# A change to a kernel

A Trainium2 kernel in Tile for eight cores. Each change is traced through the code before it is run; then its result is given, and at the end why.

## The inputs

From the reference program:

~~~python
kernel_name = 'mk_seq_preln_d1_jaxref_r4_95ad8f'
~~~

The reference program's inputs, by name, type and shape, before any split over the cores:

~~~text
L0_attn_hidden_states: bfloat16 [1, 2048, 512]
L0_attn_Wq: bfloat16 [512, 512]
L0_attn_Wk: bfloat16 [512, 512]
L0_attn_Wv: bfloat16 [512, 512]
L0_attn_Wb: bfloat16 [512, 8]
L0_attn_conv_q: bfloat16 [512, 4]
L0_attn_conv_k: bfloat16 [512, 4]
L0_attn_conv_v: bfloat16 [512, 4]
L0_attn_norm_w: bfloat16 [64]
L0_attn_Wo: bfloat16 [512, 512]
L0_ffn_gate_w: bfloat16 [16, 512]
L0_ffn_expert_up_w: bfloat16 [16, 704, 512]
L0_ffn_expert_down_w: bfloat16 [16, 512, 352]
L0_ffn_shared_up_w: bfloat16 [1408, 512]
L0_ffn_shared_down_w: bfloat16 [512, 704]
~~~

## The kernel

This version passes the check below.

~~~python
from concourse import mybir
import concourse.bass as bass
AF = mybir.ActivationFunctionType
OP = mybir.AluOpType
AX = mybir.AxisListType
BF = mybir.dt.bfloat16
F32 = mybir.dt.float32
I32 = mybir.dt.int32
G8 = [list(range(8))]
ALL = ("core_a", "core_b", "hbm")
CAP = 96
ROUNDS = (256 + CAP - 1) // CAP
def input_shard_spec():
    return {
        "L0_attn_hidden_states": (None, ALL, None),
        "L0_attn_conv_q": (ALL, None),
        "L0_attn_conv_k": (ALL, None),
        "L0_attn_conv_v": (ALL, None),
        "L0_ffn_expert_up_w": (ALL, None, None),
        "L0_ffn_expert_down_w": (ALL, None, None),
        "L0_ffn_shared_down_w": (None, ALL),
    }
def kernel(tc, ins, outs):
    nc = tc.nc
    x_d = ins["L0_attn_hidden_states"]
    out_d = outs[0]
    pid = nc.sync.partition_id()
    nosync = mybir.DependencyInfo(mybir.DependencyClass.NoSync, mybir.DependencyReason.DATA)
    cp = tc.sbuf_pool(name="const", bufs=1)
    with cp as cp, tc.sbuf_pool(name="keep", bufs=1) as kp, tc.psum_pool(name="psum", bufs=8) as pp:
        def ps(shape, dt=F32):
            return pp.tile(shape, dt, name="ps", tag="ps")
        flip = [0]
        def evac(out, in_):
            flip[0] ^= 1
            if flip[0]:
                return nc.scalar.copy(out, in_)
            return nc.vector.tensor_copy(out, in_)
        def after(inst, *earlier):
            for e in earlier:
                tc.add_manual_dep(inst.ins, e.ins.name, nosync, reason="issue order")
            return inst
        def warm(n, rhs):
            pd = ps([128, 512])
            for _ in range(n):
                nc.tensor.matmul(pd[:], onesb[:], rhs, start=True, stop=True)
        def exchange(pairs, stream, **kw):
            outs_ = [o for o, _, _ in pairs]
            with tc.collective(replica_groups=G8, shared_outs=outs_, sems=len(pairs), stream=stream) as cc:
                for sem, (o, i, pat) in zip(cc.sems, pairs):
                    kind = "rearrange" if "S" in pat.split("->")[0] else "repeat"
                    n = cc.remote_dma_broadcast_einops(o, i, remote_sem=sem, **{kind: pat})
                    cc.wait_inc(sem, n, acquire=[o])
        onesb = cp.tile([128, 128], BF, name="onesb")
        nc.gpsimd.memset(onesb[:], 1.0)
        ident = cp.tile([128, 128], BF, name="ident")
        nc.gpsimd.affine_select(
            out=ident[:], in_=onesb[:], compare_op=OP.is_equal, fill=0.0, base=0, pattern=[[-1, 128]], channel_multiplier=1
        )
        zer = cp.tile([128, 512], BF, name="zer")
        nc.vector.memset(zer[:], 0.0)
        nc.scalar.preload_act_table_set("natural_log_exp_and_others")
        eps5 = cp.tile([128, 1], F32, name="eps5")
        nc.gpsimd.memset(eps5[:], 1e-5)
        epso = cp.tile([128, 1], F32, name="epso")
        nc.gpsimd.memset(epso[:], 0.04096e-6)
        mlow = cp.tile([128, 128], BF, name="mlow")
        nc.gpsimd.memset(mlow[:], -1.0)
        nc.gpsimd.affine_select(
            out=mlow[:], in_=mlow[:], compare_op=OP.is_gt, fill=0.0, base=0, pattern=[[-1, 128]], channel_multiplier=1
        )
        mup = cp.tile([128, 128], BF, name="mup")
        nc.gpsimd.affine_select(
            out=mup[:], in_=onesb[:], compare_op=OP.is_ge, fill=0.0, base=0, pattern=[[1, 128]], channel_multiplier=-1
        )
        mupx = cp.tile([128, 128], BF, name="mupx")
        nc.gpsimd.affine_select(
            out=mupx[:], in_=onesb[:], compare_op=OP.is_gt, fill=0.0, base=0, pattern=[[1, 128]], channel_multiplier=-1
        )
        bones = cp.tile([128, 128], BF, name="bones")
        nc.gpsimd.memset(bones[:], 0.0)
        nc.gpsimd.memset(bones[0:64, 0:64], 1.0)
        nc.gpsimd.memset(bones[64:128, 64:128], 1.0)
        iota = cp.tile([128, CAP], F32, name="iota")
        nc.gpsimd.iota(iota[:], pattern=[[1, CAP]], base=1, channel_multiplier=0, allow_small_or_imprecise_dtypes=True)
        iotab = cp.tile([128, CAP], BF, name="iotab")
        nc.gpsimd.tensor_copy(iotab[:], iota[:])
        def newton_rsqrt(pool, y, v, shape):
            ti = pool.tile(shape, I32, name="nwt_i")
            t = pool.tile(shape, F32, name="nwt_t")
            nc.vector.tensor_scalar(ti[:], v.bitcast(I32), 1, None, OP.arith_shift_right)
            nc.vector.tensor_scalar(y.bitcast(I32), ti[:], -1, 0x5F3759DF, OP.mult, OP.add)
            for _ in range(3):
                nc.vector.scalar_tensor_tensor(t[:], y, -0.5, y, OP.mult, OP.mult)
                nc.vector.tensor_tensor(t[:], t[:], v, OP.mult)
                nc.vector.scalar_tensor_tensor(y, t[:], 1.5, y, OP.add, OP.mult)
        def exp_rsqrt(pool, y, v, shape, add, nm):
            t = pool.tile(shape, F32, name="lnt" + nm)
            nc.scalar.activation(t[:], v, AF.Ln, bias=add)
            return nc.scalar.activation(y, t[:], AF.Exp, scale=-0.5)
        def layernorm(pool, dst, src, nm):
            st = pool.tile([128, 2, 6], F32, name="st" + nm)
            mv = pool.tile([128, 2, 2], F32, name="mv" + nm)
            rs = pool.tile([128, 2, 2], F32, name="rs" + nm)
            for t in range(2):
                nc.vector.bn_stats(st[:, t, :], src[:, t, :])
                nc.vector.bn_aggr(mv[:, t, :], st[:, t, :])
            exp_rsqrt(pool, rs[:, :, 0], mv[:, :, 1], [128, 2], eps5[:], nm)
            nc.vector.scalar_tensor_tensor(rs[:, :, 1], mv[:, :, 0], -1.0, rs[:, :, 0], OP.mult, OP.mult)
            for t in range(2):
                nc.vector.tensor_scalar(dst[:, t, :], src[:, t, :], rs[:, t, 0:1], rs[:, t, 1:2], OP.mult, OP.add)
        def transpose_x(dst, src):
            for k2 in range(2):
                pt = ps([128, 2, 256], BF)
                for k in range(2):
                    for t in range(2):
                        kc = k2 * 2 + k
                        nc.tensor.transpose(
                            pt[:, k, t * 128 : t * 128 + 128], src[:, t, kc * 128 : kc * 128 + 128], ident[:]
                        )
                evac(dst[:, k2 * 2 : k2 * 2 + 2, :], pt[:])
        x_s = kp.tile([128, 2, 512], BF, name="x_s")
        wo = kp.tile([128, 8, 512], BF, name="wo")
        upT = kp.tile([128, 4, 2, 704], BF, name="upT")
        dnT = kp.tile([128, 2, 3, 512], BF, name="dnT")
        suT = kp.tile([128, 4, 2, 88], BF, name="suT")
        sdT = kp.tile([88, 512], BF, name="sdT")
        gT = kp.tile([128, 4, 16], BF, name="gT")
        suA = kp.tile([128, 8, 4, 2, 88], BF, name="suA")
        sdA = kp.tile([88, 8, 512], BF, name="sdA")
        kv = kp.tile([128, 8, 256], BF, name="kv")
        q = kp.tile([64, 8, 256], BF, name="q")
        beta = kp.tile([128, 8, 2], F32, name="beta")
        nwf = kp.tile([128, 1], F32, name="nwf")
        dkv = kp.tile([128, 4, 128], BF, name="dkv")
        dq = kp.tile([64, 4, 64], BF, name="dq")
        o_s = kp.tile([128, 8, 128], BF, name="o_s")
        o_r = kp.tile([128, 8, 128], BF, name="o_r")
        rows = [(0, 128), (128, 128), (256, 96), (352, 128), (480, 128), (608, 96)]
        with tc.sbuf_pool(name="raw", bufs=1) as rp:
            nc.sync.dma_start(out=x_s[:], in_=x_d[0].rearrange("(t p) d -> p t d", p=128))
            wk = rp.tile([128, 4, 512], BF, name="wk")
            wv = rp.tile([128, 4, 512], BF, name="wv")
            wq = rp.tile([128, 4, 512], BF, name="wq")
            wb = rp.tile([128, 4, 8], BF, name="wb")
            nc.scalar.dma_start(out=wk[:], in_=ins["L0_attn_Wk"][:, :].rearrange("(k p) c -> p k c", p=128))
            nc.sync.dma_start(out=wv[:], in_=ins["L0_attn_Wv"][:, :].rearrange("(k p) c -> p k c", p=128))
            nc.scalar.dma_start(out=wq[:], in_=ins["L0_attn_Wq"][:, :].rearrange("(k p) c -> p k c", p=128))
            nc.sync.dma_start(out=wb[:], in_=ins["L0_attn_Wb"][:, :].rearrange("(k p) c -> p k c", p=128))
            cvb = rp.tile([128, 2, 4], BF, name="cvb")
            nc.sync.dma_start(out=cvb[0:64, 0, :], in_=ins["L0_attn_conv_k"][:, :])
            nc.sync.dma_start(out=cvb[64:128, 0, :], in_=ins["L0_attn_conv_v"][:, :])
            nc.sync.dma_start(out=cvb[0:64, 1, :], in_=ins["L0_attn_conv_q"][:, :])
            gw = rp.tile([16, 512], BF, name="gw")
            nc.sync.dma_start(out=gw[:], in_=ins["L0_ffn_gate_w"][:, :])
            su_r = rp.tile([88, 2, 512], BF, name="su_r")
            sd_r = rp.tile([128, 4, 88], BF, name="sd_r")
            for i in range(2):
                nc.sync.dma_start(out=su_r[:, i, :], in_=ins["L0_ffn_shared_up_w"][bass.ds(pid * 88 + i * 704, 88), :])
            nc.sync.dma_start(out=sd_r[:], in_=ins["L0_ffn_shared_down_w"][:, :].rearrange("(c p) i -> p c i", p=128))
            up_r = rp.tile([128, 2, 6, 512], BF, name="up_r")
            dn_r = rp.tile([128, 2, 4, 352], BF, name="dn_r")
            for e in range(2):
                upw = ins["L0_ffn_expert_up_w"][e]
                for i, gu in ((0, 0), (3, 352)):
                    nc.sync.dma_start(
                        out=up_r[:, e, i : i + 2, :], in_=upw[gu : gu + 256, :].rearrange("(c p) d -> p c d", p=128)
                    )
                    nc.sync.dma_start(out=up_r[0:96, e, i + 2, :], in_=upw[gu + 256 : gu + 352, :])
                nc.sync.dma_start(
                    out=dn_r[:, e, :, :], in_=ins["L0_ffn_expert_down_w"][e].rearrange("(c p) i -> p c i", p=128)
                )
            nwb = rp.tile([128, 1], BF, name="nwb")
            for b in range(2):
                nc.sync.dma_start(
                    out=nwb[b * 64 : b * 64 + 64, :], in_=ins["L0_attn_norm_w"][:].rearrange("(p o) -> p o", o=1)
                )
            warm(16, zer[:])
            xn = rp.tile([128, 2, 512], BF, name="xn")
            layernorm(rp, xn, x_s, "a")
            xnT = rp.tile([128, 4, 256], BF, name="xnT")
            transpose_x(xnT, xn)
            wkv = rp.tile([128, 4, 8, 2, 64], BF, name="wkv")
            nc.vector.tensor_copy(wkv[:, :, :, 0, :], wk[:].rearrange("p k (h d) -> p k h d", d=64))
            nc.vector.tensor_copy(wkv[:, :, :, 1, :], wv[:].rearrange("p k (h d) -> p k h d", d=64))
            kv_s = rp.tile([128, 8, 256], BF, name="kv_s")
            q_s = rp.tile([64, 8, 256], BF, name="q_s")
            b_s = rp.tile([128, 8, 2], F32, name="b_s")
            pb = ps([128, 2, 8])
            for t in range(2):
                for kc in range(4):
                    nc.tensor.matmul(
                        pb[:, t, :], xnT[:, kc, t * 128 : t * 128 + 128], wb[:, kc, :], start=kc == 0, stop=kc == 3
                    )
            bt = rp.tile([128, 8, 2], F32, name="bt")
            i_bt = nc.scalar.activation(bt[:], pb[:].rearrange("p t h -> p h t"), AF.Exp, scale=-1.0)
            after(nc.scalar.preload_act_table_set("silu_and_others"), i_bt)
            nc.vector.tensor_scalar(bt[:], bt[:], 1.0, None, OP.add)
            nc.vector.reciprocal(b_s[:], bt[:])
            for h2 in range(4):
                p1 = ps([128, 2, 256])
                for i in range(2):
                    h = h2 * 2 + i
                    for kc in range(4):
                        nc.tensor.matmul(
                            p1[:, i, :],
                            wkv[:, kc, h, :, :].rearrange("p i d -> p (i d)"),
                            xnT[:, kc, :],
                            start=kc == 0,
                            stop=kc == 3,
                        )
                evac(kv_s[:, h2 * 2 : h2 * 2 + 2, :], p1[:])
            for h2 in range(4):
                p1 = ps([64, 2, 256])
                for i in range(2):
                    h = h2 * 2 + i
                    for kc in range(4):
                        i_pq = nc.tensor.matmul(
                            p1[:, i, :], wq[:, kc, h * 64 : h * 64 + 64], xnT[:, kc, :], start=kc == 0, stop=kc == 3
                        )
                evac(q_s[:, h2 * 2 : h2 * 2 + 2, :], p1[:])
            pat = "R p S f -> S p R f"
            exchange([(kv[:], kv_s[:], pat), (q[:], q_s[:], pat), (beta[:], b_s[:], pat)], "attn")
            cvf = rp.tile([128, 2, 4], F32, name="cvf")
            nc.vector.tensor_copy(cvf[:, 0, :], cvb[:, 0, :])
            nc.vector.tensor_copy(cvf[0:64, 1, :], cvb[0:64, 1, :])
            for i in range(4):
                nc.vector.tensor_scalar(dkv[:, i, :], ident[:], cvf[:, 0, i : i + 1], None, OP.mult)
                nc.vector.tensor_scalar(dq[:, i, :], ident[0:64, 0:64], cvf[0:64, 1, i : i + 1], None, OP.mult)
            for i in range(2):
                pt = ps([128, 4, 88], BF)
                for kc in range(4):
                    after(nc.tensor.transpose(pt[:, kc, :], su_r[:, i, kc * 128 : kc * 128 + 128], ident[0:88, 0:88]), i_pq)
                evac(suT[:, :, i, :], pt[:])
            pt = ps([88, 512], BF)
            for j in range(4):
                after(nc.tensor.transpose(pt[:, j * 128 : j * 128 + 128], sd_r[:, j, :], ident[:]), i_pq)
            evac(sdT[:], pt[:])
            exchange(
                [
                    (
                        suA[:].rearrange("p r k g i -> p r (k g i)"),
                        suT[:].rearrange("p k g i -> p (k g i)"),
                        "R p f -> S p R f",
                    ),
                    (sdA[:], sdT[:], "R p f -> S p R f"),
                ],
                "shared",
            )
            pt = ps([128, 4, 16], BF)
            for kc in range(4):
                after(nc.tensor.transpose(pt[:, kc, :], gw[:, kc * 128 : kc * 128 + 128], ident[0:16, 0:16]), i_pq)
            evac(gT[:], pt[:])
            for e in range(2):
                for i, (r0, rn) in enumerate(rows):
                    pt = ps([128, 4, 128], BF)
                    for kc in range(4):
                        after(nc.tensor.transpose(
                            pt[:, kc, 0:rn], up_r[0:rn, e, i, kc * 128 : kc * 128 + 128], ident[0:rn, 0:rn]
                        ), i_pq)
                    evac(upT[:, :, e, r0 : r0 + rn], pt[:, :, 0:rn])
                for c in range(3):
                    rn = rows[c][1]
                    pt = ps([128, 512], BF)
                    for j in range(4):
                        after(nc.tensor.transpose(
                            pt[0:rn, j * 128 : j * 128 + 128], dn_r[:, e, j, c * 128 : c * 128 + rn], ident[:]
                        ), i_pq)
                    evac(dnT[0:rn, e, c, :], pt[0:rn, :])
            nc.vector.tensor_scalar(nwf[:], nwb[:], 8.0, None, OP.mult)
        kvf = kv[:].rearrange("p r f -> p (r f)")
        qf = q[:].rearrange("p r f -> p (r f)")
        bet = beta[:].rearrange("p r t -> p (r t)")
        with tc.sbuf_pool(name="delta", bufs=1, reuse_waits="tile") as dp:
            for b in range(2):
                nc.sync.dma_start(
                    out=wo[b * 64 : b * 64 + 64, :, :], in_=ins["L0_attn_Wo"][:, :].rearrange("(h v) c -> v h c", v=64)
                )
            Sall = dp.tile([64, 17, 64], BF, name="Sall")
            T = [dict() for _ in range(4)]
            def tl(g, nm, shape, dt=BF, bufs=1):
                T[g][nm] = t = dp.tile(shape, dt, name=f"{nm}{g}", bufs=bufs)
                return t
            def st_conv(g):
                t0 = g * 512
                kvc = tl(g, "kvc", [128, 512])
                qc = tl(g, "qc", [64, 512])
                for src, dg, dst, M in ((kvf, dkv, kvc, 128), (qf, dq, qc, 64)):
                    pc = ps([M, 512])
                    for i in (3, 2, 1, 0):
                        s = 3 - i
                        lo = s if g == 0 else 0
                        nc.tensor.matmul(
                            pc[:, lo:512], dg[:, i, :], src[:, t0 + lo - s : t0 + 512 - s], start=i == 3, stop=i == 0
                        )
                    T[g]["silu"] = nc.scalar.activation(dst[:], pc[:], AF.Silu)
            def st_scal(g):
                kvc, qc = T[g]["kvc"], T[g]["qc"]
                ksq = tl(g, "ksq", [64, 512])
                nc.vector.tensor_tensor(ksq[:], kvc[0:64, :], kvc[0:64, :], OP.mult)
                pss = ps([128, 4])
                for j in range(4):
                    nc.tensor.matmul(
                        pss[:, j : j + 1], ksq[:, j * 128 : j * 128 + 128], onesb[0:64, 0:1], start=True, stop=True
                    )
                sc = tl(g, "sc", [128, 4, 4], F32)
                nc.vector.tensor_scalar(sc[:, 0, :], pss[:], 1e-6, None, OP.add)
                newton_rsqrt(dp, sc[:, 1, :], sc[:, 0, :], [128, 4])
                nc.vector.tensor_tensor(sc[:, 2, :], sc[:, 1, :], bet[:, g * 4 : g * 4 + 4], OP.mult)
                nc.vector.tensor_tensor(sc[:, 3, :], sc[:, 2, :], sc[:, 1, :], OP.mult)
                nmask = tl(g, "nmask", [128, 4, 128])
                for j in range(4):
                    nc.vector.tensor_scalar(nmask[:, j, :], mlow[:], sc[:, 3, j : j + 1], None, OP.mult)
            def st_g(g):
                kvc, qc, sc = T[g]["kvc"], T[g]["qc"], T[g]["sc"]
                pg = ps([128, 4, 128])
                pm = ps([128, 4, 128])
                for j in range(4):
                    sl = slice(j * 128, j * 128 + 128)
                    nc.tensor.matmul(pg[:, j, :], kvc[0:64, sl], kvc[0:64, sl], start=True, stop=True)
                for j in range(4):
                    sl = slice(j * 128, j * 128 + 128)
                    nc.tensor.matmul(pm[:, j, :], kvc[0:64, sl], qc[:, sl], start=True, stop=True)
                P = tl(g, "P", [128, 4, 128], bufs=2)
                MT = tl(g, "MT", [128, 4, 128])
                nc.vector.tensor_tensor(P[:], pg[:], T[g]["nmask"][:], OP.mult)
                nc.vector.tensor_tensor(MT[:], pm[:], mup[:].unsqueeze(1).broadcast_to([128, 4, 128]), OP.mult)
            def st_tr(g):
                kvc, sc = T[g]["kvc"], T[g]["sc"]
                eb = sc[:, 2, :].unsqueeze(2).broadcast_to([128, 4, 64])
                db = sc[:, 3, :].unsqueeze(2).broadcast_to([128, 4, 64])
                pk = ps([128, 4, 128], BF)
                for j in range(4):
                    nc.tensor.transpose(pk[:, j, :], kvc[:, j * 128 : j * 128 + 128], ident[:])
                kvt = tl(g, "kvt", [128, 4, 128])
                RV = tl(g, "RV", [128, 4, 128])
                nc.scalar.copy(kvt[:], pk[:])
                nc.gpsimd.tensor_tensor(RV[:, :, 0:64], kvt[:, :, 64:128], eb, OP.mult)
                nc.gpsimd.tensor_tensor(RV[:, :, 64:128], kvt[:, :, 0:64], db, OP.mult)
            def st_qse(g):
                qse = tl(g, "qse", [128, 2, 128])
                qc4 = T[g]["qc"][:].rearrange("p (r b t) -> p r b t", r=2, b=2)
                for b in range(2):
                    nc.scalar.activation(
                        qse[b * 64 : b * 64 + 64, :, :], qc4[:, :, b, :], AF.Square, scale=float(0.04096**0.5)
                    )
            def st_nt(g):
                P = T[g]["P"]
                PT = tl(g, "PT", [128, 4, 128], bufs=2)
                TT = tl(g, "TT", [128, 4, 128], bufs=2)
                pn = ps([128, 4, 128], BF)
                for j in range(4):
                    nc.tensor.transpose(pn[:, j, :], P[:, j, :], ident[:])
                nc.scalar.copy(PT[:], pn[:])
                nc.vector.tensor_tensor(TT[:], PT[:], ident[:].unsqueeze(1).broadcast_to([128, 4, 128]), OP.add)
            def st_sq(lv):
                def f(g):
                    P, PT = T[g]["P"], T[g]["PT"]
                    P2 = tl(g, "P", [128, 4, 128], bufs=2)
                    pa = ps([128, 4, 128])
                    for j in range(4):
                        nc.tensor.matmul(pa[:, j, :], PT[:, j, :], P[:, j, :], start=True, stop=True)
                    nc.scalar.copy(P2[:], pa[:])
                    if lv < 6:
                        PT2 = tl(g, "PT", [128, 4, 128], bufs=2)
                        pa = ps([128, 4, 128])
                        for j in range(4):
                            nc.tensor.matmul(pa[:, j, :], P[:, j, :], PT[:, j, :], start=True, stop=True)
                        if lv % 2:
                            nc.scalar.copy(PT2[:], pa[:])
                        else:
                            nc.vector.tensor_copy(PT2[:], pa[:])
                return f
            def st_tt(lv):
                def f(g):
                    P, TT = T[g]["P"], T[g]["TT"]
                    TT2 = tl(g, "TT", [128, 4, 128], bufs=2)
                    pa = ps([128, 4, 128])
                    for j in range(4):
                        nc.tensor.matmul(pa[:, j, :], P[:, j, :], TT[:, j, :], start=True, stop=True)
                    nc.vector.tensor_tensor(TT2[:], pa[:], TT[:], OP.add)
                return f
            def st_u(g):
                TT, RV = T[g]["TT"], T[g]["RV"]
                UW = tl(g, "UW", [128, 4, 128])
                pu = ps([128, 4, 128])
                for j in range(4):
                    nc.tensor.matmul(pu[:, j, :], TT[:, j, :], RV[:, j, :], start=True, stop=True)
                nc.scalar.copy(UW[:], pu[:])
            def st_ab(g):
                UW, kvt, MT, qc = T[g]["UW"], T[g]["kvt"], T[g]["MT"], T[g]["qc"]
                pab = ps([64, 4, 2, 64])
                for j in range(4):
                    nc.tensor.matmul(pab[:, j, 0, :], UW[:, j, 64:128], kvt[:, j, 0:64], start=True, stop=True)
                    nc.tensor.matmul(pab[:, j, 1, :], kvt[:, j, 0:64], UW[:, j, 0:64], start=True, stop=True)
                AT = tl(g, "AT", [64, 4, 64])
                Bn = tl(g, "Bn", [64, 4, 64], F32)
                nc.vector.tensor_tensor(
                    AT[:], ident[0:64, 0:64].unsqueeze(1).broadcast_to([64, 4, 64]), pab[:, :, 0, :], OP.subtract
                )
                nc.scalar.copy(Bn[:], pab[:, :, 1, :])
                pqt = ps([64, 4, 128])
                for j in range(4):
                    nc.tensor.matmul(pqt[:, j, :], UW[:, j, 64:128], MT[:, j, :], start=True, stop=True)
                Qt = tl(g, "Qt", [64, 4, 128])
                nc.vector.tensor_tensor(Qt[:], qc[:].rearrange("p (j t) -> p j t", j=4), pqt[:], OP.subtract)
            def st_chain(g):
                AT, Bn = T[g]["AT"], T[g]["Bn"]
                for j in range(4):
                    n = g * 4 + j
                    if n == 0:
                        nc.vector.tensor_copy(Sall[:, 1, :], Bn[:, 0, :])
                    elif n < 15:
                        pS = ps([64, 64])
                        nc.tensor.matmul(pS[:], AT[:, j, :], Sall[:, n, :], start=True, stop=True)
                        nc.vector.tensor_tensor(Sall[:, n + 1, :], pS[:], Bn[:, j, :], OP.add)
            def st_o(g):
                UW, MT, Qt, qse = T[g]["UW"], T[g]["MT"], T[g]["Qt"], T[g]["qse"]
                po = ps([128, 2, 128])
                for j in range(4):
                    n = g * 4 + j
                    o = po[(j % 2) * 64 : (j % 2) * 64 + 64, j // 2, :]
                    nc.tensor.matmul(o, UW[:, j, 0:64], MT[:, j, :], start=True, stop=n == 0)
                    if n > 0:
                        nc.tensor.matmul(o, Sall[:, n, :], Qt[:, j, :], start=False, stop=True)
                if g == 0:
                    after(nc.scalar.preload_act_table_set("natural_log_exp_and_others"), T[3]["silu"])
                osq = tl(g, "osq", [128, 2, 128])
                nc.scalar.activation(osq[:], po[:], AF.Square)
                pn2 = ps([128, 2, 128])
                nc.tensor.matmul(pn2[:], bones[:], qse[:], start=True, stop=False)
                nc.tensor.matmul(pn2[:], bones[:], osq[:], start=False, stop=True)
                osc = tl(g, "osc", [128, 2, 128], F32)
                exp_rsqrt(dp, osc[:], pn2[:], [128, 2, 128], epso[:], f"o{g}")
                nc.vector.tensor_tensor(o_s[:, g * 2 : g * 2 + 2, :], po[:], osc[:], OP.mult)
            stages = [st_conv, st_scal, st_g, st_nt, st_tr]
            for lv in range(1, 7):
                stages += [st_sq(lv), st_tt(lv)]
            stages += [st_u, st_qse, st_ab, st_chain, st_o]
            SKEW = 2
            for step in range(len(stages) + 3 * SKEW):
                for g in range(4):
                    s = step - SKEW * g
                    if 0 <= s < len(stages):
                        stages[s](g)
            exchange([(o_r[:], o_s[:], pat)], "attn")
            nc.gpsimd.tensor_scalar(wo[:, 0:4, :], wo[:, 0:4, :], nwf[:], None, OP.mult)
            nc.gpsimd.tensor_scalar(wo[:, 4:8, :], wo[:, 4:8, :], nwf[:], None, OP.mult)
            warm(12, o_s[:, 4:8, :].rearrange("p r t -> p (r t)"))
        with tc.sbuf_pool(name="moe", bufs=1, reuse_waits="tile") as mp, tc.sbuf_pool(
            name="moew", bufs=3, reuse_waits="tile"
        ) as wp:
            x1 = mp.tile([128, 2, 512], F32, name="x1")
            for b in range(2):
                pw = ps([128, 512])
                for h in range(8):
                    nc.tensor.matmul(
                        pw[:], o_r[b * 64 : b * 64 + 64, h, :], wo[b * 64 : b * 64 + 64, h, :], start=h == 0, stop=h == 7
                    )
                nc.vector.tensor_tensor(x1[:, b, :], pw[:], x_s[:, b, :], OP.add)
            warm(8, o_r[:, 4:8, :].rearrange("p r t -> p (r t)"))
            xn2 = mp.tile([128, 2, 512], BF, name="xn2")
            layernorm(mp, xn2, x1, "b")
            xn2T = mp.tile([128, 4, 256], BF, name="xn2T")
            transpose_x(xn2T, xn2)
            lg = ps([128, 2, 16])
            for t in range(2):
                for kc in range(4):
                    nc.tensor.matmul(
                        lg[:, t, :], xn2T[:, kc, t * 128 : t * 128 + 128], gT[:, kc, :], start=kc == 0, stop=kc == 3
                    )
            mx = mp.tile([128, 2], F32, name="mx")
            nc.vector.tensor_reduce(mx[:], lg[:], AX.X, OP.max)
            ex = mp.tile([128, 2, 16], F32, name="ex")
            nc.vector.tensor_tensor(ex[:], lg[:], mx[:].unsqueeze(2).broadcast_to([128, 2, 16]), OP.subtract)
            i_exp = nc.scalar.activation(ex[:], ex[:], AF.Exp)
            after(nc.scalar.preload_act_table_set("silu_and_others"), i_exp)
            gs = mp.tile([128, 2, 8], F32, name="gs")
            nc.gpsimd.memset(gs[:], -1.0)
            nc.vector.tensor_reduce(gs[:, :, 0:4], ex[:].rearrange("p t (g k) -> p t g k", g=4), AX.X, OP.max)
            m8 = mp.tile([128, 2, 8], F32, name="m8")
            for t in range(2):
                nc.vector.max(m8[:, t, :], gs[:, t, :])
            gm = mp.tile([128, 2, 4], F32, name="gm")
            nc.vector.tensor_tensor(gm[:], gs[:, :, 0:4], m8[:, :, 1:2].broadcast_to([128, 2, 4]), OP.is_ge)
            mk = mp.tile([128, 2, 16], F32, name="mk")
            nc.vector.tensor_tensor(
                mk[:].rearrange("p t (g k) -> p t g k", g=4),
                ex[:].rearrange("p t (g k) -> p t g k", g=4),
                gm[:].unsqueeze(3).broadcast_to([128, 2, 4, 4]),
                OP.mult,
            )
            m8b = mp.tile([128, 2, 8], F32, name="m8b")
            for t in range(2):
                nc.vector.max(m8b[:, t, :], mk[:, t, :])
            sel = mp.tile([128, 2, 16], F32, name="sel")
            nc.vector.tensor_tensor(sel[:], mk[:], m8b[:, :, 3:4].broadcast_to([128, 2, 16]), OP.is_ge)
            selb = mp.tile([128, 2, 16], BF, name="selb")
            nc.vector.tensor_copy(selb[:], sel[:])
            ppos = ps([128, 3, 16])
            nc.tensor.matmul(ppos[:, 0, :], mupx[:], selb[:, 0, :], start=True, stop=True)
            nc.tensor.matmul(ppos[:, 1, :], onesb[:], selb[:, 0, :], start=True, stop=False)
            nc.tensor.matmul(ppos[:, 1, :], mupx[:], selb[:, 1, :], start=False, stop=True)
            nc.tensor.matmul(ppos[:, 2, :], onesb[:], selb[:, 0, :], start=True, stop=False)
            nc.tensor.matmul(ppos[:, 2, :], onesb[:], selb[:, 1, :], start=False, stop=True)
            posm = mp.tile([128, 2, 16], F32, name="posm")
            nc.vector.scalar_tensor_tensor(posm[:], ppos[:, 0:2, :], 1.0, sel[:], OP.add, OP.mult)
            posb = mp.tile([128, 2, 16], BF, name="posb")
            nc.vector.tensor_copy(posb[:], posm[:])
            cw = mp.tile([128, 2, 16], F32, name="cw")
            ws = mp.tile([128, 2, 2], F32, name="ws")
            def gate_weights():
                nc.vector.tensor_tensor(cw[:], sel[:], mk[:], OP.mult)
                nc.vector.tensor_reduce(ws[:, :, 0], cw[:], AX.X, OP.add)
                nc.vector.tensor_reduce(ws[:, :, 1], ex[:], AX.X, OP.add)
                nc.vector.scalar_tensor_tensor(ws[:, :, 0], ws[:, :, 1], 1e-20, ws[:, :, 0], OP.mult, OP.add)
                nc.vector.reciprocal(ws[:, :, 1], ws[:, :, 0])
                nc.vector.tensor_tensor(cw[:], cw[:], ws[:, :, 1:2].broadcast_to([128, 2, 16]), OP.mult)
            cmax = mp.tile([128, 1], F32, name="cmax")
            cnt_s = mp.tile([1, 8], F32, name="cnt_s")
            cnt_r = mp.tile([1, 8, 8], F32, name="cnt_r")
            over_f = mp.tile([1, 1], F32, name="over_f")
            over = mp.tile([1, 1], I32, name="over")
            Sel = mp.tile([128, 2, 2, 8, CAP], BF, name="Sel")
            XS = [mp.tile([128, 8, 4 * CAP], BF, name=f"XS{i}") for i in range(2)]
            XR = [mp.tile([128, 8, 4, CAP], BF, name=f"XR{i}") for i in range(2)]
            Y = [mp.tile([CAP, 8, 512], BF, name=f"Y{i}") for i in range(2)]
            YR = [mp.tile([CAP, 8, 512], BF, name=f"YR{i}") for i in range(2)]
            SelW = mp.tile([128, 2, 2, 8, CAP], BF, name="SelW")
            SWT = mp.tile([CAP, 2, 8, 2, 128], BF, name="SWT")
            aS = mp.tile([88, 8, 256], BF, name="aS")
            def build_sel(dst, i, pos):
                for b in range(2):
                    nc.vector.tensor_tensor(
                        dst[:, b, i, :, :],
                        iotab[:].unsqueeze(1).broadcast_to([128, 8, CAP]),
                        pos[:, b, i::2].unsqueeze(2).broadcast_to([128, 8, CAP]),
                        OP.is_equal,
                    )
            def build_selw(dst, i, pos):
                for b in range(2):
                    for S in range(8):
                        e = 2 * S + i
                        nc.gpsimd.tensor_scalar(
                            dst[:, b, i, S, :],
                            iotab[:],
                            pos[:, b, e : e + 1],
                            cw[:, b, e : e + 1],
                            OP.is_equal,
                            OP.mult,
                        )
            def gather(i):
                xs4 = XS[i][:].rearrange("p s (k c) -> p s k c", k=4)
                for half in range(2):
                    for kc in range(4):
                        pgt = ps([128, 4, CAP])
                        for b in range(2):
                            nc.tensor.matmul(
                                pgt[:],
                                xn2[:, b, kc * 128 : kc * 128 + 128],
                                Sel[:, b, i, half * 4 : half * 4 + 4, :],
                                start=b == 0,
                                stop=b == 1,
                            )
                        evac(xs4[:, half * 4 : half * 4 + 4, kc, :], pgt[:])
            def send_x(i, stream):
                exchange([(XR[i][:].rearrange("p r k c -> p r (k c)"), XS[i][:], pat)], stream)
            silus = []
            def expert(i):
                aT = wp.tile([128, 3, 8 * CAP], BF, name="aT", bufs=2)
                for half in range(2):
                    for c in range(3):
                        r0, rn = rows[c]
                        pg = ps([128, 4, CAP])
                        pu = ps([128, 4, CAP])
                        for pq, off in ((pg, 0), (pu, 352)):
                            for kc in range(4):
                                nc.tensor.matmul(
                                    pq[0:rn, :, :],
                                    upT[:, kc, i, off + r0 : off + r0 + rn],
                                    XR[i][:, half * 4 : half * 4 + 4, kc, :],
                                    start=kc == 0,
                                    stop=kc == 3,
                                )
                        sg = wp.tile([128, 4, CAP], BF, name="sg")
                        nc.scalar.activation(sg[0:rn], pg[0:rn], AF.Silu)
                        a_ = aT[0:rn, c, half * 4 * CAP : (half + 1) * 4 * CAP].rearrange("p (r s) -> p r s", r=4)
                        nc.vector.tensor_tensor(a_, pu[0:rn], sg[0:rn], OP.mult)
                    for r in range(half * 4, half * 4 + 4):
                        py = ps([CAP, 512])
                        for c in range(3):
                            rn = rows[c][1]
                            nc.tensor.matmul(
                                py[:], aT[0:rn, c, r * CAP : r * CAP + CAP], dnT[0:rn, i, c, :], start=c == 0, stop=c == 2
                            )
                        evac(Y[i][:, r, :], py[:])
            def send_y(i, stream):
                exchange([(YR[i][:], Y[i][:], pat)], stream)
            def build_swt(i):
                for S4 in range(0, 8, 4):
                    pt = ps([CAP, 4, 2, 128], BF)
                    for S in range(4):
                        for b in range(2):
                            nc.tensor.transpose(pt[:, S, b, :], SelW[:, b, i, S4 + S, :], ident[:])
                    evac(SWT[:, i, S4 : S4 + 4, :, :], pt[:])
            def shared_up(c0, c1):
                for c in range(c0, c1):
                    pg = ps([88, 2, 256])
                    for g_ in range(2):
                        for kc in range(4):
                            nc.tensor.matmul(
                                pg[:, g_, :], suA[:, c, kc, g_, :], xn2T[:, kc, :], start=kc == 0, stop=kc == 3
                            )
                    sg = wp.tile([88, 256], BF, name="sgs")
                    a = nc.scalar.activation(sg[:], pg[:, 0, :], AF.Silu)
                    tc.add_manual_dep(a.ins, i_exp.ins.name, nosync, reason="one table switch")
                    nc.vector.tensor_tensor(aS[:, c, :], pg[:, 1, :], sg[:], OP.mult)
            shared_up(0, 4)
            build_sel(Sel, 0, posb)
            gather(0)
            send_x(0, "x0")
            build_sel(Sel, 1, posb)
            gather(1)
            send_x(1, "x1")
            shared_up(4, 8)
            gate_weights()
            nc.vector.tensor_reduce(cmax[:], ppos[:, 2, :], AX.X, OP.max)
            nc.vector.tensor_copy(cnt_s[:], cmax[0:1, :].broadcast_to([1, 8]))
            exchange([(cnt_r[:], cnt_s[:], "R p f -> S p R f")], "cnt")
            nc.vector.tensor_reduce(over_f[:], cnt_r[:], AX.XY, OP.max)
            nc.vector.tensor_copy(over[:], over_f[:])
            for i in range(2):
                build_selw(SelW, i, posm)
            expert(0)
            send_y(0, "x0")
            for i in range(2):
                build_swt(i)
            expert(1)
            send_y(1, "x1")
            ov = nc.values_load(over[0:1, 0:1], min_val=0, max_val=256)
            pos_r = mp.tile([128, 2, 16], F32, name="pos_r")
            ROUND_IF = ROUNDS > 1
            def combine(extra):
                pys = [ps([128, 512]) for _ in range(2)]
                if extra:
                    for b in range(2):
                        for c in range(8):
                            nc.tensor.matmul(
                                pys[b][:], aS[:, c, b * 128 : b * 128 + 128], sdA[:, c, :], start=c == 0, stop=False
                            )
                for i in range(2):
                    for b in range(2):
                        for S in range(8):
                            nc.tensor.matmul(
                                pys[b][:],
                                SWT[:, i, S, b, :],
                                YR[i][:, S, :],
                                start=not extra and i == 0 and S == 0,
                                stop=i == 1 and S == 7,
                            )
                for b in range(2):
                    nc.vector.tensor_tensor(x1[:, b, :], pys[b][:], x1[:, b, :], OP.add)
            y = mp.tile([128, 2, 512], BF, name="y")
            fin = mp.tile([128, 2, 8, 512], BF, name="fin")
            combine(True)
            if ROUND_IF:
                with tc.If(ov > CAP):
                    for rd in range(1, ROUNDS):
                        nc.vector.tensor_scalar(pos_r[:], posm[:], -float(CAP * rd), None, OP.add)
                        nc.vector.tensor_copy(posb[:], pos_r[:])
                        for i in range(2):
                            build_sel(Sel, i, posb)
                            gather(i)
                            send_x(i, f"x{i}")
                            build_selw(SelW, i, pos_r)
                            build_swt(i)
                        for i in range(2):
                            expert(i)
                            send_y(i, f"x{i}")
                        combine(False)
            for b in range(2):
                nc.vector.tensor_copy(y[:, b, :], x1[:, b, :])
                exchange([(fin[:, b, :, :], y[:, b, :], "R p f -> S p R f")], f"f{b}")
                nc.sync.dma_start(
                    out=out_d[0].rearrange("(r b p) d -> b p r d", b=2, p=128)[b], in_=fin[:, b, :, :]
                )
~~~

## The check

Each version is built for the chip and then run in the instruction-level simulator with its race detector on. The run must end, and the outputs must be finite and agree with the reference within bounds. A version can fail by a data race, a semaphore race, a deadlock, NaN or inf, wrong values, a read of memory that it has not written, or a refusal by the build. The simulator fills memory that was never written with NaN and refuses most reads of bytes that still belong to an earlier tile. Tile gives a tile its slot at its first write; tiles of one tag take their slots in the order in which the code first writes them, while other ready work may be reordered; a deadlock over slots is found when the kernel is built.

## Change 1, to the kernel above

~~~diff
--- before.py
+++ after.py
@@ -77,6 +77,12 @@
         nc.gpsimd.affine_select(
             out=mupx[:], in_=onesb[:], compare_op=OP.is_gt, fill=0.0, base=0, pattern=[[1, 128]], channel_multiplier=-1
         )
+        mlow64 = cp.tile([128, 64], BF, name="mlow64")
+        id64 = cp.tile([128, 64], BF, name="id64")
+        for lo in (0, 64):
+            sl = slice(lo, lo + 64)
+            nc.gpsimd.tensor_copy(mlow64[sl, :], mlow[sl, sl])
+            nc.gpsimd.tensor_copy(id64[sl, :], ident[sl, sl])
         bones = cp.tile([128, 128], BF, name="bones")
         nc.gpsimd.memset(bones[:], 0.0)
         nc.gpsimd.memset(bones[0:64, 0:64], 1.0)
@@ -294,49 +300,67 @@
                             pc[:, lo:512], dg[:, i, :], src[:, t0 + lo - s : t0 + 512 - s], start=i == 3, stop=i == 0
                         )
                     T[g]["silu"] = nc.scalar.activation(dst[:], pc[:], AF.Silu)
-            def st_scal(g):
-                kvc, qc = T[g]["kvc"], T[g]["qc"]
+            shr = {}
+            def st_ksq(g):
+                kvc = T[g]["kvc"]
                 ksq = tl(g, "ksq", [64, 512])
                 nc.vector.tensor_tensor(ksq[:], kvc[0:64, :], kvc[0:64, :], OP.mult)
-                pss = ps([128, 4])
-                for j in range(4):
+                if g == 0:
+                    shr["pss"] = ps([128, 16])
+                for j in range(4):
+                    n = g * 4 + j
                     nc.tensor.matmul(
-                        pss[:, j : j + 1], ksq[:, j * 128 : j * 128 + 128], onesb[0:64, 0:1], start=True, stop=True
+                        shr["pss"][:, n : n + 1], ksq[:, j * 128 : j * 128 + 128], onesb[0:64, 0:1], start=True, stop=True
                     )
-                sc = tl(g, "sc", [128, 4, 4], F32)
-                nc.vector.tensor_scalar(sc[:, 0, :], pss[:], 1e-6, None, OP.add)
-                newton_rsqrt(dp, sc[:, 1, :], sc[:, 0, :], [128, 4])
-                nc.vector.tensor_tensor(sc[:, 2, :], sc[:, 1, :], bet[:, g * 4 : g * 4 + 4], OP.mult)
+            sc = dp.tile([128, 4, 16], F32, name="sc")
+            def st_scal(g):
+                if g:
+                    return
+                nc.vector.tensor_scalar(sc[:, 0, :], shr["pss"][:], 1e-6, None, OP.add)
+                newton_rsqrt(dp, sc[:, 1, :], sc[:, 0, :], [128, 16])
+                nc.vector.tensor_tensor(sc[:, 2, :], sc[:, 1, :], bet, OP.mult)
                 nc.vector.tensor_tensor(sc[:, 3, :], sc[:, 2, :], sc[:, 1, :], OP.mult)
-                nmask = tl(g, "nmask", [128, 4, 128])
-                for j in range(4):
-                    nc.vector.tensor_scalar(nmask[:, j, :], mlow[:], sc[:, 3, j : j + 1], None, OP.mult)
+            def dg(g, lo=0, hi=128):
+                return sc[lo:hi, 3, g * 4 : g * 4 + 4].unsqueeze(2).broadcast_to([hi - lo, 4, 64])
             def st_g(g):
-                kvc, qc, sc = T[g]["kvc"], T[g]["qc"], T[g]["sc"]
-                pg = ps([128, 4, 128])
+                kvc = T[g]["kvc"]
+                pg = T[g]["pg"] = ps([128, 2, 4, 64])
+                for j in range(4):
+                    h0, h1 = (slice(j * 128 + h * 64, j * 128 + h * 64 + 64) for h in range(2))
+                    nc.tensor.matmul(pg[0:64, 0, j, :], kvc[0:64, h0], kvc[0:64, h0], start=True, stop=True)
+                    nc.tensor.matmul(pg[64:128, 0, j, :], kvc[0:64, h1], kvc[0:64, h1], start=True, stop=True)
+                    nc.tensor.matmul(pg[64:128, 1, j, :], kvc[0:64, h1], kvc[0:64, h0], start=True, stop=True)
+            def st_mt(g):
+                kvc, qc = T[g]["kvc"], T[g]["qc"]
                 pm = ps([128, 4, 128])
-                for j in range(4):
-                    sl = slice(j * 128, j * 128 + 128)
-                    nc.tensor.matmul(pg[:, j, :], kvc[0:64, sl], kvc[0:64, sl], start=True, stop=True)
                 for j in range(4):
                     sl = slice(j * 128, j * 128 + 128)
                     nc.tensor.matmul(pm[:, j, :], kvc[0:64, sl], qc[:, sl], start=True, stop=True)
-                P = tl(g, "P", [128, 4, 128], bufs=2)
                 MT = tl(g, "MT", [128, 4, 128])
-                nc.vector.tensor_tensor(P[:], pg[:], T[g]["nmask"][:], OP.mult)
                 nc.vector.tensor_tensor(MT[:], pm[:], mup[:].unsqueeze(1).broadcast_to([128, 4, 128]), OP.mult)
+            def st_n(g):
+                nmask = tl(g, "nmask", [128, 4, 64])
+                eng = nc.gpsimd if g > 1 else nc.vector
+                eng.tensor_tensor(nmask[:], mlow64[:].unsqueeze(1).broadcast_to([128, 4, 64]), dg(g), OP.mult)
+                P = tl(g, "P", [128, 4, 64], bufs=2)
+                N21 = tl(g, "N21", [128, 4, 64])
+                pg = T[g]["pg"]
+                nc.vector.tensor_tensor(P[:], pg[:, 0], nmask[:], OP.mult)
+                nc.vector.scalar_tensor_tensor(N21[64:128], pg[64:128, 1], -1.0, dg(g, 64, 128), OP.mult, OP.mult)
+            H = (slice(0, 64), slice(64, 128))
             def st_tr(g):
-                kvc, sc = T[g]["kvc"], T[g]["sc"]
-                eb = sc[:, 2, :].unsqueeze(2).broadcast_to([128, 4, 64])
-                db = sc[:, 3, :].unsqueeze(2).broadcast_to([128, 4, 64])
+                kvc = T[g]["kvc"]
                 pk = ps([128, 4, 128], BF)
                 for j in range(4):
                     nc.tensor.transpose(pk[:, j, :], kvc[:, j * 128 : j * 128 + 128], ident[:])
                 kvt = tl(g, "kvt", [128, 4, 128])
+                nc.scalar.copy(kvt[:], pk[:])
+            def st_rv(g):
+                kvt = T[g]["kvt"]
                 RV = tl(g, "RV", [128, 4, 128])
-                nc.scalar.copy(kvt[:], pk[:])
+                eb = sc[:, 2, g * 4 : g * 4 + 4].unsqueeze(2).broadcast_to([128, 4, 64])
                 nc.gpsimd.tensor_tensor(RV[:, :, 0:64], kvt[:, :, 64:128], eb, OP.mult)
-                nc.gpsimd.tensor_tensor(RV[:, :, 64:128], kvt[:, :, 0:64], db, OP.mult)
+                nc.gpsimd.tensor_tensor(RV[:, :, 64:128], kvt[:, :, 0:64], dg(g), OP.mult)
             def st_qse(g):
                 qse = tl(g, "qse", [128, 2, 128])
                 qc4 = T[g]["qc"][:].rearrange("p (r b t) -> p r b t", r=2, b=2)
@@ -346,27 +370,30 @@
                     )
             def st_nt(g):
                 P = T[g]["P"]
-                PT = tl(g, "PT", [128, 4, 128], bufs=2)
-                TT = tl(g, "TT", [128, 4, 128], bufs=2)
-                pn = ps([128, 4, 128], BF)
-                for j in range(4):
-                    nc.tensor.transpose(pn[:, j, :], P[:, j, :], ident[:])
+                PT = tl(g, "PT", [128, 4, 64], bufs=2)
+                TT = tl(g, "TT", [128, 4, 64], bufs=2)
+                pn = ps([128, 4, 64], BF)
+                for j in range(4):
+                    for h in H:
+                        nc.tensor.transpose(pn[h, j, :], P[h, j, :], ident[h, h])
                 nc.scalar.copy(PT[:], pn[:])
-                nc.vector.tensor_tensor(TT[:], PT[:], ident[:].unsqueeze(1).broadcast_to([128, 4, 128]), OP.add)
+                nc.vector.tensor_tensor(TT[:], pn[:], id64[:].unsqueeze(1).broadcast_to([128, 4, 64]), OP.add)
             def st_sq(lv):
                 def f(g):
                     P, PT = T[g]["P"], T[g]["PT"]
-                    P2 = tl(g, "P", [128, 4, 128], bufs=2)
-                    pa = ps([128, 4, 128])
+                    P2 = tl(g, "P", [128, 4, 64], bufs=2)
+                    pa = ps([128, 4, 64])
                     for j in range(4):
-                        nc.tensor.matmul(pa[:, j, :], PT[:, j, :], P[:, j, :], start=True, stop=True)
+                        for h in H:
+                            nc.tensor.matmul(pa[h, j, :], PT[h, j, :], P[h, j, :], start=True, stop=True)
                     nc.scalar.copy(P2[:], pa[:])
-                    if lv < 6:
-                        PT2 = tl(g, "PT", [128, 4, 128], bufs=2)
-                        pa = ps([128, 4, 128])
+                    if lv < 5:
+                        PT2 = tl(g, "PT", [128, 4, 64], bufs=2)
+                        pa = ps([128, 4, 64])
                         for j in range(4):
-                            nc.tensor.matmul(pa[:, j, :], P[:, j, :], PT[:, j, :], start=True, stop=True)
-                        if lv % 2:
+                            for h in H:
+                                nc.tensor.matmul(pa[h, j, :], P[h, j, :], PT[h, j, :], start=True, stop=True)
+                        if g < 3:
                             nc.scalar.copy(PT2[:], pa[:])
                         else:
                             nc.vector.tensor_copy(PT2[:], pa[:])
@@ -374,18 +401,40 @@
             def st_tt(lv):
                 def f(g):
                     P, TT = T[g]["P"], T[g]["TT"]
-                    TT2 = tl(g, "TT", [128, 4, 128], bufs=2)
-                    pa = ps([128, 4, 128])
+                    TT2 = tl(g, "TT", [128, 4, 64], bufs=2)
+                    pa = ps([128, 4, 64])
                     for j in range(4):
-                        nc.tensor.matmul(pa[:, j, :], P[:, j, :], TT[:, j, :], start=True, stop=True)
+                        for h in H:
+                            nc.tensor.matmul(pa[h, j, :], P[h, j, :], TT[h, j, :], start=True, stop=True)
                     nc.vector.tensor_tensor(TT2[:], pa[:], TT[:], OP.add)
                 return f
+            def st_x(g):
+                TT, N21 = T[g]["TT"], T[g]["N21"]
+                T11 = tl(g, "T11", [64, 4, 64])
+                X = tl(g, "X", [64, 4, 64])
+                pt = ps([64, 4, 64], BF)
+                for j in range(4):
+                    nc.tensor.transpose(pt[:, j, :], TT[0:64, j, :], ident[0:64, 0:64])
+                px = ps([64, 4, 64])
+                for j in range(4):
+                    nc.tensor.matmul(px[:, j, :], N21[64:128, j, :], TT[64:128, j, :], start=True, stop=True)
+                nc.scalar.copy(T11[:], pt[:])
+                nc.vector.tensor_copy(X[:], px[:])
+            def st_t21(g):
+                T11, X = T[g]["T11"], T[g]["X"]
+                TX = tl(g, "TX", [64, 4, 64])
+                px = ps([64, 4, 64])
+                for j in range(4):
+                    nc.tensor.matmul(px[:, j, :], T11[:, j, :], X[:, j, :], start=True, stop=True)
+                nc.scalar.copy(TX[:], px[:])
             def st_u(g):
-                TT, RV = T[g]["TT"], T[g]["RV"]
+                TT, TX, RV = T[g]["TT"], T[g]["TX"], T[g]["RV"]
                 UW = tl(g, "UW", [128, 4, 128])
                 pu = ps([128, 4, 128])
                 for j in range(4):
-                    nc.tensor.matmul(pu[:, j, :], TT[:, j, :], RV[:, j, :], start=True, stop=True)
+                    nc.tensor.matmul(pu[0:64, j, :], TT[0:64, j, :], RV[0:64, j, :], start=True, stop=True)
+                    nc.tensor.matmul(pu[64:128, j, :], TT[64:128, j, :], RV[64:128, j, :], start=True, stop=False)
+                    nc.tensor.matmul(pu[64:128, j, :], TX[:, j, :], RV[0:64, j, :], start=False, stop=True)
                 nc.scalar.copy(UW[:], pu[:])
             def st_ab(g):
                 UW, kvt, MT, qc = T[g]["UW"], T[g]["kvt"], T[g]["MT"], T[g]["qc"]
@@ -432,21 +481,20 @@
                 nc.tensor.matmul(pn2[:], bones[:], osq[:], start=False, stop=True)
                 osc = tl(g, "osc", [128, 2, 128], F32)
                 exp_rsqrt(dp, osc[:], pn2[:], [128, 2, 128], epso[:], f"o{g}")
-                nc.vector.tensor_tensor(o_s[:, g * 2 : g * 2 + 2, :], po[:], osc[:], OP.mult)
-            stages = [st_conv, st_scal, st_g, st_nt, st_tr]
-            for lv in range(1, 7):
+                nc.vector.scalar_tensor_tensor(o_s[:, g * 2 : g * 2 + 2, :], po[:], nwf[:], osc[:], OP.mult, OP.mult)
+            stages = [st_conv, st_ksq, st_g, st_mt, st_tr, st_scal, st_n, st_nt, st_rv]
+            for lv in range(1, 6):
                 stages += [st_sq(lv), st_tt(lv)]
-            stages += [st_u, st_qse, st_ab, st_chain, st_o]
-            SKEW = 2
-            for step in range(len(stages) + 3 * SKEW):
+            stages += [st_x, st_t21, st_u, st_qse, st_ab, st_chain, st_o]
+            pre = stages.index(st_scal)
+            for g in range(4):
+                for f in stages[:pre]:
+                    f(g)
+            for f in stages[pre:]:
                 for g in range(4):
-                    s = step - SKEW * g
-                    if 0 <= s < len(stages):
-                        stages[s](g)
+                    f(g)
             exchange([(o_r[:], o_s[:], pat)], "attn")
-            nc.gpsimd.tensor_scalar(wo[:, 0:4, :], wo[:, 0:4, :], nwf[:], None, OP.mult)
-            nc.gpsimd.tensor_scalar(wo[:, 4:8, :], wo[:, 4:8, :], nwf[:], None, OP.mult)
-            warm(12, o_s[:, 4:8, :].rearrange("p r t -> p (r t)"))
+            warm(2, o_s[:, 4:8, :].rearrange("p r t -> p (r t)"))
         with tc.sbuf_pool(name="moe", bufs=1, reuse_waits="tile") as mp, tc.sbuf_pool(
             name="moew", bufs=3, reuse_waits="tile"
         ) as wp:
@@ -458,7 +506,6 @@
                         pw[:], o_r[b * 64 : b * 64 + 64, h, :], wo[b * 64 : b * 64 + 64, h, :], start=h == 0, stop=h == 7
                     )
                 nc.vector.tensor_tensor(x1[:, b, :], pw[:], x_s[:, b, :], OP.add)
-            warm(8, o_r[:, 4:8, :].rearrange("p r t -> p (r t)"))
             xn2 = mp.tile([128, 2, 512], BF, name="xn2")
             layernorm(mp, xn2, x1, "b")
             xn2T = mp.tile([128, 4, 256], BF, name="xn2T")
~~~

### Trace

1. The hunks, in order.
- Constants: `mlow64` and `id64`, [128, 64] BF, copied by GpSimd from the diagonal blocks of `mlow` and `ident`.
- `st_ksq`/`st_scal`: one PSUM tile `shr["pss"]` [128, 16] and one `sc` [128, 4, 16] replace four of each.
- `st_g`, `st_mt`, `st_n`: `pg` becomes [128, 2, 4, 64] and stays live until `st_n`; `P` shrinks to [128, 4, 64]; `N21` is new.
- `st_tr`/`st_rv` are split.
- `st_nt`, `st_sq`, `st_tt`: work runs per 64-partition half.
- `st_x`, `st_t21`, `st_u`: the off-diagonal block is built and applied.
- `st_o`: `nwf` goes into `o_s`; the scaling of `wo` goes away.
- The loop order changes, there are five levels instead of six, and the warm matmuls are fewer.

2. Constants. `mlow` holds -1 where partition > column. Slices [0:64, 0:64] and [64:128, 64:128] each give a strict lower triangle, and `ident` gives two 64-identities. Both sources are written earlier. The copies keep each partition, so start partitions 0 and 64 agree between input and output.

3. Who fills `pss` before it is read? The prefix loop runs `st_ksq` for g = 0, 1, 2, 3, writing columns 0..3, 4..7, 8..11 and 12..15. `st_scal(0)` comes after that loop and reads all 16. Every matmul has `start=True`; the Trainium skill (PSUM) says this clears bits and not data, and none of these columns accumulates later. `bet` has 8*2 = 16 columns in order n = 2r+t, matching n = g*4+j. `st_scal` returns at once for g = 1..3, after g = 0 has filled `sc`.

4. Can PSUM slots deadlock? `pg` is 2*4*64*4 = 2048 bytes, one bank. At the end of the prefix the live tiles are `pss` and four `pg`: 5 of 8. For g = 3 the temporaries are two `pc`, `pm` and `pk`, each freed by an activation, a multiply or a copy that needs neither `sc` nor `st_n`. Three slots circulate. Slots come from a free pool, so a long-lived `pss` does not hold up a fixed rotation. After `st_n` all five are released.

5. Is any part of `pg` read unwritten? The writes cover [0:64, 0], [64:128, 0] and [64:128, 1]. `P` reads `pg[:, 0]` and `N21` reads `pg[64:128, 1]`. The hole [0:64, 1] has no reader. `N21[0:64]` is unwritten too, and `st_x` takes only `N21[64:128, j, :]`.

6. Names. The function `dg` and the loop variable in `for src, dg, dst, M in` share a name, but the loop variable is local to `st_conv`. `T[g]["pg"]` is set in `st_g`. `T[g]["sc"]` has no remaining reader, since `st_tr` and `st_g` no longer look it up. `H` is defined before any stage runs.

7. Algebra. N has blocks N11, N21, N22. `TT` starts as I + N^T per half; levels 1..5 multiply in powers 2, 4, 8, 16, 32, covering exponents to 63, which suffices for 64x64 strict triangles. `PT2` is made for lv 1..4, and lv 5 uses that of lv 4. `X` = N21^T T22^T; `T11` is the transpose of `TT[0:64]`; `TX` = T11^T X = (T22 N21 T11)^T. In `st_u` the upper half is T11 RV0 and the lower T22 RV1 + TX^T RV0, the block inverse applied. The sign of `N21` is the scalar -1.0 times row factor `sc[:, 3]`, matching the old mask.

8. Rotation of `P`, `PT`, `TT` with `bufs=2`. For lv = 3, the new `P` takes the slot of lv 1, whose last readers are `st_sq(2)` and `st_tt(1)`, both earlier. `TT` at lv 3 replaces that of lv 1, read last by `st_tt(2)`. The final `TT` is the last of its tag and survives to `st_u`.

9. Operands. `pn` is a BF transpose output with runs of 64 elements, so pairs are aligned; input, identity and output halves share start partitions. VectorE reads one PSUM input in `TT`, `N21` and the `o_s` multiply. GpSimd takes `nmask` for g = 2, 3 from SBUF only. `pn` is read by ScalarE and VectorE, which Tile serializes by bank.

10. Row tiles. In `st_nt`, `st_sq` and `st_tt`, halves (row 0, column 0) and (row 64, column 64) write one bank in different quadrants. In `st_u`, `TT[64:128]` (row 64) and then `TX[:]` (row 0) write `pu[64:128, j, :]`, one bank and the same quadrants. Does this collide? The Trainium skill (PSUM) reports that two TensorE writes from different row tiles of one tiling mode into one bank x quadrant raise a collision on the chip; Tile gives only queue order between them. Against that, the TensorE page states that matmuls start and end in program order, so the accumulating value is ordered. Whether the simulator's detector models overlap of row tiles is not settled by any printed line. This stays open as the main risk.

11. Accumulation in `pu`: the lower half's start and its accumulation are adjacent; the upper half's `start=True` for j+1 touches quadrants 0 and 1 only, and the lower one for j+1 clears bits after j is complete.

12. `nwf`. Partition b*64+v of `o_s` holds channel v, and `nwf` repeats the weight in both halves. The exchange keeps p, so scaling before it equals scaling `wo` after it. `nwf` is written in the raw block, before `st_o`. The removed GpSimd multiplies leave `wo` as loaded, and matmuls still wait on its DMAs. `T[3]["silu"]` exists before `st_o(0)`, because all convolutions precede it.

13. Weighing. Data flow, slots, shapes and algebra all close. The riskiest new access is the `TX` accumulation into `pu[64:128]`; program order of matmuls covers its value, while a bank conflict across row tiles remains possible. The forecast is a pass, with a PSUM conflict as the leading alternative.

Verdict before the run: it passes the check (chance of passing: 66 in 100).

### Result

The version failed with a data race.

~~~text
concourse.bass_interp.WorkerRaceCondition: Worker process crashed during simulation: 1 (exit code 1), 2 (exit code 1), 3 (exit code 1), 4 (exit code 1), 5 (exit code 1), 6 (exit code 1), 7 (exit code 1), 8 (exit code 1)
Worker 1 raised bass_rust.PsumBankConflict: PSUM bank conflict (core 0): PE WRITE(ps_1498) and the earlier PE WRITE(ps_1498) both use PSUM bank 3, partitions 64-95, and nothing orders them: the earlier instruction is PE instruction #1684 and engine PE is only synchronized with PE instructions through #1656. PSUM collision: two Tensor Engine matmuls from different row tiles (stationary operands at SBUF partitions 64 and 0, tiling mode 64x64) write the same PSUM bank quadrant (partitions 64-127 and 64-127) without ordering. The PE array runs different row tiles of one tiling mode concurrently; o [cut]
Prior Instruction I-1500 :  PE Matmult out=[dt.float32@ps_1498_set+32768:[[512, 64], [1, 128]]] in=[dt.bfloat16@RV0_785_set+32768:[[512, 64], [1, 128]], dt.bfloat16@TT0_1369_set+16384:[[256, 64], [1, 64]]] start_tensor_calc=True stop_tensor_calc=False tile_size=(64, 64) tile_position=(64, 64) ldweights=False  layer=timed_kernel
Current Instruction I-1501 :  PE Matmult out=[dt.float32@ps_1498_set+32768:[[512, 64], [1, 128]]] in=[dt.bfloat16@RV0_785_set:[[512, 64], [1, 128]], dt.bfloat16@TX0_1469_set:[[256, 64], [1, 64]]] start_tensor_calc=False stop_tensor_calc=True tile_size=(64, 64) tile_position=(0, 64) ldweights=False  layer=timed_kernel
Prior Instruction Traceback:
File "kernel.py", line 495, in kernel
f(g)
File "kernel.py", line 436, in st_u
nc.tensor.matmul(pu[64:128, j, :], TT[64:128, j, :], RV[64:128, j, :], start=True, stop=False)
~~~

## Trying a fix

Step 10 found it. In `st_u`, I-1500 reads `TT[64:128]` at position (64, 64) and I-1501 reads `TX` at (0, 64); both write bank 3, partitions 64-127, unordered. One 128-row matmul, with `TX` stacked on the lower `TT`, needs no second row tile.

~~~diff
--- before.py
+++ after.py
@@ -423,9 +423,10 @@
             def st_t21(g):
                 T11, X = T[g]["T11"], T[g]["X"]
-                TX = tl(g, "TX", [64, 4, 64])
+                TX = tl(g, "TX", [128, 4, 64])
+                nc.vector.tensor_copy(TX[64:128], T[g]["TT"][64:128])
                 px = ps([64, 4, 64])
                 for j in range(4):
                     nc.tensor.matmul(px[:, j, :], T11[:, j, :], X[:, j, :], start=True, stop=True)
-                nc.scalar.copy(TX[:], px[:])
+                nc.scalar.copy(TX[0:64], px[:])
             def st_u(g):
                 TT, TX, RV = T[g]["TT"], T[g]["TX"], T[g]["RV"]
@@ -434,6 +435,5 @@
                 for j in range(4):
                     nc.tensor.matmul(pu[0:64, j, :], TT[0:64, j, :], RV[0:64, j, :], start=True, stop=True)
-                    nc.tensor.matmul(pu[64:128, j, :], TT[64:128, j, :], RV[64:128, j, :], start=True, stop=False)
-                    nc.tensor.matmul(pu[64:128, j, :], TX[:, j, :], RV[0:64, j, :], start=False, stop=True)
+                    nc.tensor.matmul(pu[64:128, j, :], TX[:, j, :], RV[:, j, :], start=True, stop=True)
                 nc.scalar.copy(UW[:], pu[:])
             def st_ab(g):
~~~

Each quadrant pair of `pu` now gets one matmul per `j`: rows 0-63 add the `TX` term and rows 64-127 the lower `TT` term, so no accumulation crosses row tiles. `TX` keeps its 512 bytes per partition and both halves are written. The upper matmul stays at row 0 in other quadrants; `st_o` already mixes 128-row and 64-row matmuls in one bank. The remaining risk is a later fault in `st_ab` to `st_o` that the stop hid, which looks small. Chance of passing: 86 in 100.

The patched version passed the check.

The run confirms that one matmul over 128 partitions per `j` for the lower half ends the conflict and keeps the outputs within bounds, though the patched version was not run on a chip. It cures the fault: no second row tile writes `pu[64:128]`. It gives up only the separate 64-row matmul there, and adds one VectorE copy of the lower `TT` per group.

## Why change 1 failed

The Trainium skill's PSUM page decides the case: different row tiles may not write one bank quadrant at the same time, and software must order them. Between two TensorE writes in a row to one tile, such as these, Tile adds nothing beyond queue order.

Before the change, `st_u` issued one matmul over all 128 partitions per `j`. On a chip the fault is likely to show too: that page measured error 1004 from 4 fp32 columns up, and these outputs have 128.

The trace in hindsight. Step 10 found the exact pair and then left it open: "Whether the simulator's detector models overlap of row tiles is not settled by any printed line." The check names a race detector, and the PSUM page names this collision as a hardware error, which was reason enough to forecast a failure. Step 13 turned the order of matmuls into "program order of matmuls covers its value" and kept the forecast at a pass. Queue order alone does not avoid the collision.

Step 10 rightly separates the per-half work of `st_nt`, `st_sq` and `st_tt`: row 0 goes with partitions 0-63 and row 64 with 64-127, so no quadrant is shared.

Step 11 looked only at written bits. Its "the lower one for j+1 clears bits after j is complete" rests on queue order alone: that matmul is at row 64 and the `TX` matmul before it at row 0, the same conflict in the other order. The patched version has neither pair.

To carry over. When a matmul is split into partition halves, list for each PSUM bank quadrant the start partitions of the stationary operands that write it; two different row tiles of one tiling mode with no wait between them can collide, accumulation included.
